# A change to a kernel

A Trainium2 kernel in raw Bass. Each change is traced through the code before it is run; then its result is given, and at the end why.

## The inputs

From the reference program:

~~~python
kernel_name = 'mk_macaron_d1_jaxref_r4_429858'
_drawn_inputs = setup_inputs
def setup_inputs(seed: int=0):
    np.random.seed(seed)
    _w = jnp.asarray
    def _L0_attn_setup():
        import jax, jax.numpy as jnp
        import numpy as np
        def _sin_rpe(Lq, d_model, dtype):
            inv_freq = 1.0 / 10000.0 ** (jnp.arange(0, d_model, 2, dtype=jnp.float32) / d_model)
            pos = jnp.arange(-(Lq - 1), Lq, dtype=jnp.float32)
            ang = pos[:, None] * inv_freq[None, :]
            emb = jnp.zeros((2 * Lq - 1, d_model), dtype=jnp.float32)
            emb = emb.at[:, 0::2].set(jnp.sin(ang)).at[:, 1::2].set(jnp.cos(ang))
            return emb.astype(dtype)
        def _rel_shift(x):
            B, H, Lq, Lr = x.shape
            xp = jnp.concatenate([jnp.zeros((B, H, Lq, 1), x.dtype), x], axis=-1)
            xp = xp.reshape(B, H, Lr + 1, Lq)
            return xp[:, :, 1:].reshape(B, H, Lq, Lr)[..., Lr - Lq:]
        key = jax.random.key(seed)
        ks = jax.random.split(key, 7)
        B, Lq, D, H = (1, 512, 256, 16)
        d_head = D // H
        s = 0.02
        return {'w': jax.random.normal(ks[0], (B, Lq, D), jnp.float32), 'Wq': jax.random.normal(ks[1], (D, D), jnp.float32) * s, 'Wk': jax.random.normal(ks[2], (D, D), jnp.float32) * s, 'Wv': jax.random.normal(ks[3], (D, D), jnp.float32) * s, 'Wr': jax.random.normal(ks[4], (D, D), jnp.float32) * s, 'u_bias': jax.random.normal(ks[5], (H, d_head), jnp.float32) * 0.02, 'v_bias': jax.random.normal(ks[6], (H, d_head), jnp.float32) * 0.02}
    _L0_attn_in = _L0_attn_setup()
    def _L0_ffn_setup():
        import jax, jax.numpy as jnp
        import numpy as np
        TOP_K = 2
        key = jax.random.key(seed)
        k1, k2, k3, k4 = jax.random.split(key, 4)
        B_, S, D = (4, 2048, 256)
        E, R = (8, 16)
        x = jax.random.normal(k1, (B_, S, D), dtype=jnp.float32)
        Wg = jax.random.normal(k2, (D, E), dtype=jnp.float32) * 0.02
        A = jax.random.normal(k3, (E, D, R), dtype=jnp.float32) * 0.02
        Bm = jax.random.normal(k4, (E, R, D), dtype=jnp.float32) * 0.02
        return {'x': x, 'Wg': Wg, 'A': A, 'B': Bm}
    _L0_ffn_in = _L0_ffn_setup()
    _d = {'L0_attn_w': _L0_attn_in['w'], 'L0_attn_Wq': _L0_attn_in['Wq'], 'L0_attn_Wk': _L0_attn_in['Wk'], 'L0_attn_Wv': _L0_attn_in['Wv'], 'L0_attn_Wr': _L0_attn_in['Wr'], 'L0_attn_u_bias': _L0_attn_in['u_bias'], 'L0_attn_v_bias': _L0_attn_in['v_bias'], 'L0_ffn_Wg': _L0_ffn_in['Wg'], 'L0_ffn_A': _L0_ffn_in['A'], 'L0_ffn_B': _L0_ffn_in['B']}
    _x0 = _d['L0_attn_w']
    _d['L0_attn_w'] = jax.random.normal(jax.random.fold_in(jax.random.key(seed), 1), (2, 2048, 256), dtype=_x0.dtype)
    del _x0
    return _d
def setup_inputs(seed=0):
    import zlib
    import numpy as np
    out = dict(_drawn_inputs(seed))
    spreads = {}
    factors = {'L0_attn_Wq': 8.0,
     'L0_attn_Wk': 8.0,
     'L0_attn_Wv': 7.583,
     'L0_attn_Wr': 8.0,
     'L0_attn_u_bias': 8.0,
     'L0_attn_v_bias': 8.0,
     'L0_ffn_Wg': 3.617,
     'L0_ffn_A': 3.114,
     'L0_ffn_B': 3.123}
    for name, (base, spread) in spreads.items():
        noise = np.random.default_rng([zlib.crc32(name.encode()), seed]).standard_normal(out[name].shape)
        drawn = base * np.exp(spread * noise) if base else spread * noise
        out[name] = jnp.asarray(drawn.astype(out[name].dtype))
    for name, factor in factors.items():
        out[name] = (out[name] * factor).astype(out[name].dtype)
    return out
~~~

## The kernel

This version passes the check below. Parts that the changes do not touch are left out, as marked.

~~~python
from contextlib import ExitStack
import concourse.bass as bass
from concourse import mybir
ALU = mybir.AluOpType
ACT = mybir.ActivationFunctionType
AX = mybir.AxisListType
F32 = mybir.dt.float32
BF16 = mybir.dt.bfloat16
U32 = mybir.dt.uint32
P = 128
Q_PARTS = (0, 0, 0, 1, 1, 2)
EPS = 1e-5
def build_program(nc, x, wq_t, wk_t, wv_t, wr_t, u_bias, bias_blocks, w_in, w_out, pos_t, ident, fold, iota, out):
    NB, L, D = x.shape
    E = iota.shape[2]
    ER = w_out.shape[0]
    R = ER // E
    H, DH = 16, D // 16
    KT = D // P
    NI = L // P
    NPOS = 2 * L
    WIN = L + P
    TG = 4
    GT = TG * P
    GB = L // GT
    NG = NB * GB
    HEADS = NB * H
    STACK = len(Q_PARTS) * DH
    VW = DH + 1
    SCALE = float(DH) ** -0.5
    NEG = -3.0e38
    BANK = 512
    assert (P, D, DH, KT, ER) == (128, 256, 16, 2, 128)
    ctx = ExitStack()
    with ctx:
        def sb(name, shape, dt=F32):
            return ctx.enter_context(nc.sbuf_tensor(name, shape, dt))
        def sem(name):
            return ctx.enter_context(nc.semaphore(name))
        def banks(c, tag):
            return [c.enter_context(nc.psum_tensor(f"bank{i}_{tag}", [P, BANK], F32)) for i in range(8)]
        qu_parts = nc.dram_tensor("qu_parts", (3, HEADS * DH, L), BF16, kind="Internal").ap()
        k_parts = nc.dram_tensor("k_parts", (3, HEADS * DH, L), BF16, kind="Internal").ap()
        pos_parts = nc.dram_tensor("pos_parts", (3, H * DH, NPOS), BF16, kind="Internal").ap()
        pos_bias_parts = nc.dram_tensor("pos_bias_parts", (3, H, NPOS), BF16, kind="Internal").ap()
        v_heads = nc.dram_tensor("v_heads", (HEADS, P, NI * VW), F32, kind="Internal").ap()
        x_one = nc.dram_tensor("x_one", (NB, L, D), F32, kind="Internal").ap()
        attended = nc.dram_tensor("attended", (HEADS, P, NI * DH), F32, kind="Internal").ap()
# ... lines 49 to 52 left out
        def token_tiles(ap):
            return ap.rearrange("b (n p) d -> p (b n) d", p=P)
        def by_head(ap):
            return ap.rearrange("p (h d) -> p h d", h=H)
        NORM_STEPS = 2 * TG + 1
        FFN_STEPS = NORM_STEPS + 3 * TG + 7
        LANES = 2
        NPAIR = GB // LANES
        def in_step(*lanes):
            while lanes:
                lanes = [lane for lane in lanes if next(lane, "ended") != "ended"]
        def two_banks(bank, lane):
            return bank[2 * lane:2 * lane + 2] * 2
        def ffn_buffers(c, banks_of_lane, tag):
            def s(name, shape, dt=F32):
                return c.enter_context(nc.sbuf_tensor(f"{name}_{tag}", shape, dt))
            return dict(
                bank=banks_of_lane,
                norm=s("normed", [P, TG, D]), norm_t=s("normed_t", [P, KT, GT]),
                stats=s("stats", [P, TG, 6]), mean_var=s("mean_var", [P, TG, 2]), rstd=s("rstd", [P, TG]),
                var=s("var", [P, TG]), root=s("root", [P, TG]),
                logits=s("logits", [P, TG, E]), top=s("top", [P, TG, 8]), top_i=s("top_i", [P, TG, 8], U32),
                top_f=s("top_f", [P, TG, 2]), diff=s("diff", [P, TG]), ex=s("ex", [P, TG]),
                den=s("den", [P, TG]), w=s("w_top", [P, 2, TG]), mask=s("mask", [P, 2, TG, E]),
                gate=s("gate", [P, TG, E]), hw=s("hw", [P, TG, ER]), hw_t=s("hw_t", [P, GT]))
        def ffn_sems(tag):
            names = ("var", "rooted", "normed", "norm_tp", "norm_t", "hidden", "diff", "exp", "gated", "gated_tp", "gated_t",
                     "ffn", "chain", "y")
            return {n: sem(f"{n}_{tag}") for n in names}
        def wait_apart(eng, semaphore, count):
            eng.wait_ge(semaphore, count)
            eng.nop(nofuse=True)
# ... lines 85 to 102 left out
        def pairs(one_bank, width):
            return one_bank[:, 0:2 * width].rearrange("p (t c) -> p t c", t=2)
        def root(act, B, S, no):
            act.wait_ge(S["var"], no)
            act.activation(B["root"][:, :], B["var"][:, :], ACT.Sqrt).then_inc(S["rooted"], 1)
# ... lines 108 to 167 left out
        def ffn_act(act, B, S, g, no):
            root(act, B, S, no)
            yield
            for kt in range(KT):
                act.wait_ge(S["norm_tp"], g * KT + (kt + 1))
                act.copy(B["norm_t"][:, kt, :], B["bank"][kt][:, :]).then_inc(S["norm_t"], 1)
            yield
            act.wait_ge(S["diff"], g + 1)
            act.activation(B["ex"][:, :], B["diff"][:, :], ACT.Exp).then_inc(S["exp"], 1)
            yield
            act.wait_ge(S["gated_tp"], g + 1)
            act.copy(B["hw_t"][:, :], B["bank"][0][:, :]).then_inc(S["gated_t"], 1)
        def transpose_normed(pe, B, transposed):
            for kt in range(KT):
                for t in range(TG):
                    last = pe.matmul(B["bank"][kt][:, t * P:(t + 1) * P], lhsT=B["norm"][:, t, kt * P:(kt + 1) * P],
                                     rhs=ident_sb[:, :], is_transpose=True, start=True, stop=True)
                last.then_inc(transposed, 1)
# ... lines 186 to 208 left out
        FT, RING = 4, 6
        GQ = FT * P
        QW = GQ + 16
        RUNS = ((0, 3), (3, 2), (5, 1))
        NLOAD = 16 * len(RUNS)
        def first_of_head(name, shape, dt=BF16):
            return ctx.enter_context(nc.sbuf_tensor(name, shape, dt))
# ... lines 216 to 224 left out
        def load_same(sp, dst, src, row, lo, n, loaded):
            for first, count in RUNS:
                part = Q_PARTS[first]
                sp.dma_start(dst[first * DH:(first + count) * DH, 0:n],
                             src[part:part + 1, bass.ds(row, DH), lo:lo + n].rearrange("s r n -> r s n")
                             .to_broadcast([DH, count, n]))\
                    .then_inc(loaded, 16)
        def load_apart(sp, dst, src, row, n, loaded, runs):
            for first, count in runs:
                sp.dma_start(dst[first * DH:(first + count) * DH, 0:n],
                             src[0:count, bass.ds(row, DH), 0:n].rearrange("s r n -> r s n")).then_inc(loaded, 16)
        def load_head_bias(sp, dst, head, loaded):
            sp.dma_start(dst[STACK:STACK + 3, :].rearrange("s (o n) -> s o n", o=1),
                         pos_bias_parts[:, bass.ds(head, 1), :]).then_inc(loaded, 16)
        def load_values(sp, dst, head, loaded):
            sp.dma_start(dst[:, :, :].rearrange("p t w -> p (t w)"),
                         v_heads[bass.ds(head, 1), :, :].rearrange("o p n -> p (o n)")).then_inc(loaded, 16)
        with ExitStack() as c1:
            def s1(name, shape, dt=F32):
                return c1.enter_context(nc.sbuf_tensor(name, shape, dt))
# ... lines 245 to 248 left out
            QB = 32
            blocks_sb = s1("blocks_sb", [P, 2, KT, QB])
            pos_sb = s1("pos_sb", [P, 2, KT, BANK])
            NPJ = 2 * KT
            NSPLIT = 2 * KT
            NPC = NPOS // BANK
            PER_BANK = P // QB
            ROUNDS = NG // LANES
            bank = banks(c1, "one")
            LB, LS = [], []
# ... lines 259 to 280 left out
            def chunks_in(slot):
                return len(range(slot, NPC, NSPLIT)) + (PER_BANK if slot == NPC % NSPLIT else 0)
            SPLIT_AT = 6
            SPLITS = list(range(SPLIT_AT, SPLIT_AT + NSPLIT))
            SLOTS = 18
            POS_SLOTS = (0, 0, 0, 0, 4, 8, 11, 14, 17)
            def pos_bank(m):
                return bank[4 + m]
            def bias_bank(lane):
                return bank[6 + lane]
            def by_round(first, first_slots, second, second_slots, positions):
                for i in range(ROUNDS + 1):
# ... lines 293 to 295 left out
                    for slot in range(SLOTS):
                        if i == 0:
                            for c, at in enumerate(POS_SLOTS):
                                if at == slot:
                                    positions(c)
                        for slots, lane in both:
                            if slot in slots:
                                next(lane, "ended")
            def batch_and_group(lane, i):
                return i // NPAIR, i % NPAIR * LANES + lane
            @block.sync
            def _(sp):
                def load_pos(c):
                    sp.dma_start(pos_sb[:, c % 2],
                                 pos_t[:, c * BANK:(c + 1) * BANK].rearrange("(k p) n -> p k n", p=P))\
                        .then_inc(pos_loaded[c % 2], 16)
                def store_pos(c):
                    for m, (B, S) in enumerate(zip(LB, LS)):
                        sp.wait_ge(S["part3"], c + 1)
                        sp.dma_start(pos_parts[:, m * P:(m + 1) * P, c * BANK:(c + 1) * BANK].rearrange("s r n -> r s n"),
                                     B["part"][:, c % NSPLIT]).then_inc(S["stored"][c % NSPLIT], 16)
                def store_pos_bias():
                    for lane, (B, S) in enumerate(zip(LB, LS)):
                        sp.wait_ge(S["part3"], NPC + 1)
                        for i in range(PER_BANK):
                            first = (lane * PER_BANK + i) * BANK
                            sp.dma_start(pos_bias_parts[:, :, first:first + BANK].rearrange("s h n -> h s n"),
                                         B["part"][i * QB:i * QB + H, NPC % NSPLIT])\
                                .then_inc(S["stored"][NPC % NSPLIT], 16)
# ... lines 325 to 335 left out
                def load_x(b):
                    sp.dma_start(x_all[:, b * NI:(b + 1) * NI, :], x[b].rearrange("(n p) d -> p n d", p=P))\
                      .then_inc(x_loaded[b], 16)
# ... lines 339 to 341 left out
                def positions(c):
                    if 1 < c < NPC:
                        for S in LS:
                            sp.wait_ge(S["projected"], c - 1)
                        load_pos(c)
                    if c < NB:
                        load_x(c)
                    if c:
                        store_pos(c - 1)
                    if c == NPC:
                        store_pos_bias()
                def store_values(B, S, i, b, q):
                    sp.wait_ge(S["v_out"], (i + 1) * TG)
                    sp.dma_start(v_heads[b * H:(b + 1) * H, :, q * (TG * VW):(q + 1) * (TG * VW)]
                                 .rearrange("h p n -> p h n"),
                                 B["v"][:, :, :, :].rearrange("p h t w -> p h (t w)")).then_inc(S["v_stored"], 16)
                def first(lane, i):
                    B, S = LB[lane], LS[lane]
                    b, q = batch_and_group(lane, i)
                    sp.wait_ge(S["y"], (i + 1) * TG)
                    sp.dma_start(token_tiles(x_one)[:, (b * GB + q) * TG:(b * GB + q + 1) * TG, :],
                                 B["x_one"][i % 2][:, :, :]).then_inc(S["x_one_stored"], 16)
                    yield
                def second(lane, i):
                    B, S = LB[lane], LS[lane]
                    b, q = batch_and_group(lane, i)
                    if lane == 0 and i == ROUNDS - 1:
                        load_first_head()
                    for j in range(NSPLIT):
                        if j == KT and i == ROUNDS - 1:
                            store_values(B, S, i, b, q)
                        if lane == LANES - 1 and i == ROUNDS - 1:
                            sp.wait_ge(part3_last, j + 1)
                        else:
# ... lines 376 to 383 left out
                def load_first_head():
# ... lines 385 to 388 left out
                    sp.wait_ge(q_padded, 2 * RING)
                    load_apart(sp, pos[0], pos_parts, 0, NPOS, head_pos_loaded[0], RUNS)
                    load_head_bias(sp, pos[0], 0, head_pos_loaded[0])
                    load_same(sp, q[0], qu_parts, 0, 0, QW, q_loaded[0])
                    load_apart(sp, ks[0], k_parts, 0, L, ks_loaded[0], RUNS)
                    for j in range(1, FT):
                        load_same(sp, q[j], qu_parts, 0, j * GQ, GQ if j == FT - 1 else QW, q_loaded[j])
# ... lines 396 to 403 left out
            def _(pe):
                def project_bias(c):
                    lane, i = c // PER_BANK, c % PER_BANK
                    for m, (B, S) in enumerate(zip(LB, LS)):
                        pe.wait_ge(S["proj_out"], c + 1)
                        last = pe.matmul(bias_bank(lane)[i * QB:(i + 1) * QB, :], lhsT=blocks_sb[:, 1, m, :],
                                         rhs=B["proj"][:, c % NPJ, :], start=(m == 0), stop=(m == KT - 1))
                    last.then_inc(biased, 1)
# ... lines 412 to 427 left out
                def first(lane, i):
                    B, S = LB[lane], LS[lane]
                    if i:
                        pe.wait_ge(S["y"], i * TG)
                    yield from ffn_pe(pe, B, S, i, w_in_sb, w_out_sb)
                def second(lane, i):
                    B, S = LB[lane]["second"], LS[lane]
# ... lines 435 to 465 left out
            def _(act):
# ... lines 467 to 485 left out
                def first(lane, i):
                    yield from ffn_act(act, LB[lane], LS[lane], i, i + 1)
                def second(lane, i):
                    B, S = LB[lane], LS[lane]
# ... lines 490 to 496 left out
                    def project_out(j):
                        act.wait_ge(S["projected"], i * NPJ + (NPC + j + 1))
                        act.copy(B["proj"][:, j, :], two["bank"][j % 2][:, :]).then_inc(S["proj_out"], 1)
                    def part_1(j):
                        act.wait_ge(S["proj_out"], i * NPJ + (NPC + j + 1))
                        act.wait_ge(S["stored"][j], 16 * (i + 1 + chunks_in(j)))
                        act.activation(B["part"][:, j, 0, :], B["proj"][:, j, :], ACT.Identity,
                                       scale=1.0 if j < KT else -1.0, bias=bias_sb[:, j:j + 1] if j < KT else 0.0)\
                            .then_inc(S["part1"], 1)
# ... lines 506 to 520 left out
                    yield
                    for t in range(TG):
                        act.wait_ge(S["v_projected"], 2 * i + (t // 2 + 1))
                        if t == 0:
                            act.wait_ge(S["v_stored"], 16 * (i + 1))
                        act.copy(B["v"][:, :, t, 0:DH], by_head(pairs(two["bank"][t // 2], D)[:, t % 2, :]))\
                           .then_inc(S["v_out"], 1)
                by_round(first, [1, 4, 8, 15], second, [1, 4, 5] + SPLITS + [SPLIT_AT + NSPLIT], positions)
            @block.vector
            def _(dve):
                def rest_1(B, S, number, slot, p, by, op):
                    dve.wait_ge(S["part1"], number + 1)
                    whole = B["proj"][:, p, :] if p is not None else bias_bank(LS.index(S))[:, :]
                    dve.scalar_tensor_tensor(B["rest"][:, slot, :], whole, by, B["part"][:, slot, 0, :],
                                             op, ALU.subtract).then_inc(S["rest1"], 1)
                for i in range(RING):
                    dve.memset(q[i][0:STACK, GQ:QW], 0.0).then_inc(q_padded, 1)
                    dve.memset(q[i][STACK:STACK + 3, :], 1.0).then_inc(q_padded, 1)
                dve.wait_ge(w_loaded, 16 * 11)
                dve.tensor_tensor(blocks_sb[:, 1, :, :], blocks_sb[:, 1, :, :], blocks_sb[:, 0, :, :], ALU.subtract)\
                   .then_inc(blocks_ready, 1)
                def positions(c):
                    for B, S in zip(LB, LS):
                        if c >= NSPLIT:
                            dve.wait_ge(S["part3"], c - NSPLIT + 1)
                        rest_1(B, S, c, c % NSPLIT, c % NPJ if c < NPC else None, -1.0, ALU.mult)
                def first(lane, i):
                    B, S = LB[lane], LS[lane]
                    b, q = batch_and_group(lane, i)
                    dve.wait_ge(x_loaded[b], 16)
                    yield from ffn_dve(dve, B, S, i, i * FFN_STEPS, i + 1,
                                       lambda t: by_head(x_all[:, b * NI + q * TG + t, :]),
                                       lambda t: by_head(B["x_one"][i % 2][:, t, :]), S["x_one_stored"])
                def second(lane, i):
                    B, S = LB[lane], LS[lane]
                    wait_apart(dve, S["y"], (i + 1) * TG)
                    yield from layer_norm(dve, B["second"], S["second"], i * NORM_STEPS, i + 1,
                                          lambda t: by_head(B["x_one"][i % 2][:, t, :]), S["normed2"])
                    yield
                    for j in range(NSPLIT):
                        dve.wait_ge(S["part3"], i * NSPLIT + (NPC + 1 + j - (NSPLIT - 1)) if i else NPC + 1)
                        rest_1(B, S, i * NSPLIT + (NPC + 1 + j), j, j,
                               bias_sb[:, j:j + 1] if j < KT else -1.0, ALU.add if j < KT else ALU.mult)
                        if lane == LANES - 1 and i == ROUNDS - 1:
                            dve.wait_ge(S["rest1"], i * NSPLIT + (NPC + 1 + j + 1))
                            dve.tensor_copy(B["part"][:, j, 1, :], B["rest"][:, j, :]).then_inc(part2_last, 1)
                            dve.wait_ge(part2_last, j + 1)
                            dve.tensor_tensor(B["part"][:, j, 2, :], B["rest"][:, j, :], B["part"][:, j, 1, :],
                                              ALU.subtract).then_inc(part3_last, 1)
                        yield
                by_round(first, list(range(4)) + list(range(5, 15)) + [SLOTS - 1], second, list(range(4)) + SPLITS,
                         positions)
            @block.gpsimd
            def _(pool):
                for B, S in zip(LB, LS):
                    pool.memset(B["v"][:, :, :, DH:VW], 1.0).then_inc(S["v_padded"], 1)
                def parts_2_and_3(B, S, number, slot):
                    wait_apart(pool, S["rest1"], number + 1)
                    pool.tensor_copy(B["part"][:, slot, 1, :], B["rest"][:, slot, :]).then_inc(S["part2"], 1)
                    pool.wait_ge(S["part2"], number + 1)
                    pool.tensor_tensor(B["part"][:, slot, 2, :], B["rest"][:, slot, :], B["part"][:, slot, 1, :],
                                       ALU.subtract).then_inc(S["part3"], 1)
                for c in range(NPC + 1):
                    for B, S in zip(LB, LS):
                        parts_2_and_3(B, S, c, c % NSPLIT)
                for i in range(ROUNDS):
                    for j in range(NSPLIT):
                        for B, S in zip(LB, LS[:-1] if i == ROUNDS - 1 else LS):
                            parts_2_and_3(B, S, i * NSPLIT + (NPC + 1 + j), j)
        QUAD, SRC = 32, 2
        MWIN = L + QUAD
        to_move = sb("to_move", [P, SRC * FT, MWIN])
        to_move_runs = to_move[:, :, :].rearrange("p t w -> p (t w)")
        x_again = to_move_runs[:, 0:NB * NI * D].rearrange("p (n d) -> p n d", d=D)
        attended_sb = to_move_runs[:, NB * NI * D:2 * NB * NI * D].rearrange("p (h t d) -> p h t d", h=HEADS, t=NI)
        x_again_loaded = [sem(f"x_one_loaded{b}") for b in range(NB)]
        assert 2 * NB * NI * D <= SRC * FT * MWIN and HEADS * NI * DH == NB * NI * D
        with ExitStack() as c2:
            def s2(name, shape, dt=F32):
                return c2.enter_context(nc.sbuf_tensor(name, shape, dt))
            def ps2(name, width):
                return c2.enter_context(nc.psum_tensor(name, [P, width], F32))
            CLUSTER = 4
            MOVE_ORDER = [CLUSTER * c + i for i in range(CLUSTER) for c in range(QUAD // CLUSTER)]
            DST, HALVES = 3, 2
            NK, NH = L // BANK, 2
            HALF = L // NH
            TILES, GROUPS = HEADS * NI, HEADS * NI // FT
            ITEMS = FT * NK + 1
            NT = 12 * NI
            FIRST, STEPS = 4, 2
            PAIR = NB * NI
            POS_AHEAD, AC_AHEAD = 11, 2
            PSL = 4
            assert FIRST + STEPS * NT < TILES - 3 * NI // 2 and NT % (FT * DST) == 0 and NT % (FT * RING) == 0 and NT % (2 * PAIR) == 0
            low = s2("low", [P, 16, NH])
            score = s2("score", [P, DST * FT, MWIN])
            ks.append(s2("ks1", [STACK, L], BF16))
            pos.append(s2("pos1", [STACK + 3, NPOS], BF16))
            vs.append(s2("vs1", [P, NI, VW]))
            prob_t = s2("prob_t", [P, PSL, BANK])
            acc_sb = s2("acc_sb", [P, FT * P])
            rden = s2("rden", [P, FT])
            head_out = s2("head_out", [P, 2, NI, DH])
            POS = [ps2(f"pos_bank{i}", BANK) for i in range(3)]
            AC = ps2("ac_bank", HALF)
            PT = [ps2(f"pt_bank{i}", BANK) for i in range(2)]
            ACC = ps2("acc_bank", FT * P)
            pos_loaded = head_pos_loaded
            output_stored = [sem(f"output_stored{u}") for u in range(2)]
            moved = [sem(f"moved{i}") for i in range(DST)]
            acc_zeroed = sem("acc_zeroed")
            pos_full, pos_out = sem("pos_full"), sem("pos_out")
            ac_full, added, exped = sem("ac_full"), sem("added"), sem("exped")
            turned, weighed = sem("turned"), sem("weighed")
            copied, copied_act = sem("copied"), sem("copied_act")
            acc_out, fin_full, fin_used, inverted = sem("acc_out"), sem("fin_full"), sem("fin_used"), sem("inverted")
            block = c2.enter_context(nc.Block())
            def tile_steps(eng, body, past):
                for k in range(FIRST):
                    body(0, k)
                with eng.Fori(0, STEPS) as step:
                    for k in range(FIRST, FIRST + NT):
                        body(step, k)
                for k in range(FIRST, TILES - STEPS * NT + past):
                    body(STEPS, k)
            def there(step, n, per_step=NT, total=TILES):
                return not isinstance(step, int) or 0 <= step * per_step + n < total
            def group_there(step, j):
                return there(step, j, NT // FT, GROUPS)
            def head_there(step, h):
                return there(step, h, NT // NI, HEADS)
            def tile(step, k):
                return step * NT + k
            def group(step, j):
                return step * (NT // FT) + j
            def use_of_q(step, j):
                return step * (NT // FT // RING) + j // RING
            def use_of_two(step, n, per_step):
                return step * (per_step // 2) + n // 2
            def wait_copied(eng, step, k, c):
                done, names = (copied_act, BY_ACT) if (k % FT, c) in BY_ACT else (copied, BY_DVE)
                eng.wait_ge(done, group(step, k // FT) * len(names) + (names.index((k % FT, c)) + 1))
            def use_of_dst(step, j):
                return step * (NT // FT // DST) + j // DST
            def slot(k):
                return k % (DST * FT)
            MADE_AT = (range(0), range(0, 6), range(6, 12), range(12, ITEMS))
            FOLD_AT = MADE_AT[0].stop
            ACT_COPIES = ((1, 3), (), (3,), (3,))
            COPIES = [(k, c) for k in range(FT) for c in range(NK)]
            BY_ACT = [(k, c) for k, c in COPIES if c in ACT_COPIES[k]]
            BY_DVE = [(k, c) for k, c in COPIES if c not in ACT_COPIES[k]]
            def fold_no(k):
                return (k - FT) // FT
            def ring(m):
                return POS[(m + (m >= FOLD_AT)) % 3]
            def made_at(k, h):
                items = MADE_AT[k % FT]
                middle = (items.start + items.stop) // 2
                return range(items.start, middle) if h == 0 else range(middle, items.stop)
            RUN = FT * MWIN - QUAD
            score_runs = score[:, :, :].rearrange("p t w -> p (t w)")
            @block.gpsimd
            def _(pool):
                def move(step, j):
                    wait_apart(pool, pos_out, group(step, j) * ITEMS + ITEMS)
                    if there(step, FT * (j - DST)):
                        wait_apart(pool, turned, tile(step, FT * (j - DST + 1)) * NK)
                    src, dst = j % SRC * FT, j % DST * FT
                    first = src * MWIN + QUAD - 1
                    for s in MOVE_ORDER:
                        pool.dma_start(score_runs[s::QUAD, dst * MWIN:dst * MWIN + RUN],
                                       to_move_runs[s::QUAD, first - s:first - s + RUN]).then_inc(moved[j % DST], 16)
                for j in range(DST):
                    move(0, j)
                with pool.Fori(0, STEPS) as step:
                    for j in range(DST, DST + NT // FT):
                        move(step, j)
                for j in range(DST, GROUPS - STEPS * (NT // FT)):
                    move(STEPS, j)
            @block.sync
            def _(sp):
                def head(step, h):
                    return h % NB * H + step * (NT // PAIR) + h // NB
                def load_q(step, j):
                    load_same(sp, q[j % RING], qu_parts, head(step, j // FT) * DH, j % FT * GQ,
                              GQ if j % FT == FT - 1 else QW, q_loaded[j % RING])
                def load_ks(step, h, runs):
                    load_apart(sp, ks[h % 2], k_parts, head(step, h) * DH, L, ks_loaded[h % 2], runs)
                def load_pos(step, pair, runs):
                    load_apart(sp, pos[pair % 2], pos_parts, (step * (NT // PAIR) + pair) * DH, NPOS, pos_loaded[pair % 2], runs)
                def load_pos_bias(step, pair):
                    load_head_bias(sp, pos[pair % 2], step * (NT // PAIR) + pair, pos_loaded[pair % 2])
                def load_vs(step, h):
                    load_values(sp, vs[h % 2], head(step, h), vs_loaded[h % 2])
                def store(step, h):
                    sp.dma_start(attended[bass.ds(head(step, h), 1), :, :].rearrange("o p n -> p (o n)"),
                                 head_out[:, h % 2].rearrange("p t d -> p (t d)")).then_inc(output_stored[h % 2], 16)
                POS_RUN_AT = (4, 7, 10)
                KS_FIRST, KS_RUN_AT, VS_AT = 13, (0, 2, 5), 9
                def positions_made(step, k):
                    wait_apart(sp, pos_full, group(step, k // FT) * ITEMS + (k % FT + 1) * NK + (k % FT == FT - 1))
                def contents_made(step, k):
                    wait_apart(sp, ac_full, tile(step, k) * NH + NH)
                def body(step, k):
                    if isinstance(step, int) and tile(step, k) == TILES - 4:
                        load_stage_two()
                    j = k // FT + RING - 1
                    if k % FT == 1 and group_there(step, j):
                        if k >= FT:
                            contents_made(step, k - 2)
                        load_q(step, j)
                    pair = k // PAIR + 1
                    if k % PAIR in POS_RUN_AT and there(step, pair * PAIR):
                        if k % PAIR == POS_RUN_AT[0]:
                            positions_made(step, k + POS_AHEAD)
                        load_pos(step, pair, [RUNS[POS_RUN_AT.index(k % PAIR)]])
                        if k % PAIR == POS_RUN_AT[-1]:
                            load_pos_bias(step, pair)
                    at = (k + NI - KS_FIRST) % NI
                    h = (k + NI - KS_FIRST) // NI + 1
                    if at in KS_RUN_AT and h > 1 and head_there(step, h):
                        if at == 0:
                            contents_made(step, k + AC_AHEAD)
                        load_ks(step, h, [RUNS[KS_RUN_AT.index(at)]])
                    h = k // NI + 1
                    if k % NI == VS_AT and head_there(step, h):
                        wait_apart(sp, weighed, tile(step, k) * NK)
                        load_vs(step, h)
                    h = (k - 3) // NI - 1
                    if k % NI == 3 and head_there(step, h):
                        wait_apart(sp, fin_used, group(step, (h + 1) * FT))
                        store(step, h)
                def load_stage_two():
                    for d in range(DST):
                        sp.wait_ge(moved[d], 16 * QUAD * len(range(d, GROUPS, DST)))
                    for b in range(NB):
                        sp.wait_ge(output_stored[b], 16 + 16 * (HEADS // 2 - 1))
                    for b in range(NB):
                        sp.dma_start(x_again[:, b * NI:(b + 1) * NI, :], token_tiles(x_one)[:, b * NI:(b + 1) * NI, :])\
                          .then_inc(x_again_loaded[b], 16)
                        sp.dma_start(attended_sb[:, b * H:(b + 1) * H - 1].rearrange("p h t d -> p h (t d)"),
                                     attended[b * H:(b + 1) * H - 1].rearrange("h p n -> p h n"))\
                          .then_inc(x_again_loaded[b], 16)
                for u in range(2):
                    sp.sem_inc(output_stored[u], 16)
                for j in range(FT, RING - 1):
                    load_q(0, j)
                load_ks(0, 1, RUNS)
                tile_steps(sp, body, 4)
                for u in range(2):
                    sp.wait_ge(output_stored[u], 16 * (HEADS // 2) + 16)
            @block.tensor
            def _(pe):
                def quads(dst, col, step, k, first, width):
                    u, i = k // PAIR % 2, k % NI
                    for row in range(0, P, QUAD):
                        moves = P - QUAD - row
                        split = min(max((i + 1) * P - moves - first, 0), width)
                        at = (NI - 1 - i) * P + moves + first
                        for lo, hi, ahead in ((0, split, 0), (split, width, 1)):
                            if hi > lo:
                                q0 = i % FT * P + row + ahead
                                last = pe.matmul(dst[row:row + QUAD, col + lo:col + hi],
                                                 lhsT=q[k // FT % RING][:, q0:q0 + QUAD],
                                                 rhs=pos[u][:, at + lo:at + hi], start=True, stop=True)
                    return last
                def positions(step, j, m):
                    number = group(step, j) * ITEMS + m
                    k, c = j * FT + m // NK, m % NK
                    if m == 0:
                        pe.wait_ge(q_loaded[j % RING], use_of_q(step, j) * NLOAD + NLOAD)
                    if m == 0 and k % PAIR == 0:
                        pe.wait_ge(pos_loaded[k // PAIR % 2], use_of_two(step, k // PAIR, NT // PAIR) * (NLOAD + 16) + (NLOAD + 16))
                    if m == FOLD_AT + 2:
                        i = j - POS_AHEAD // FT - 2
                        if group_there(step, i):
                            pe.wait_ge(fin_used, group(step, i) + 1)
                    elif m == FOLD_AT or m == FOLD_AT + 1:
                        if j or not isinstance(step, int):
                            pe.wait_ge(pos_out, number - 1)
                    elif j or m > 2 or not isinstance(step, int):
                        pe.wait_ge(pos_out, number - 2)
                    if m < ITEMS - 1:
                        last = quads(ring(m), 0, step, k, c * BANK, BANK)
                    else:
                        for f in range(FT):
                            last = quads(ring(m), f * QUAD, step, j * FT + f, L, QUAD)
                    last.then_inc(pos_full, 1)
                def fold(step, k):
                    j = fold_no(k)
                    pe.wait_ge(acc_out, group(step, j) + 1)
                    if there(step, k + 1 + POS_AHEAD):
                        pe.wait_ge(pos_out, group(step, (k + 1 + POS_AHEAD) // FT) * ITEMS + (FOLD_AT - 2))
                    else:
                        pe.wait_ge(pos_out, GROUPS * ITEMS)
                        pe.wait_ge(fin_used, group(step, j))
                    for f in range(FT):
                        last = pe.matmul(POS[FOLD_AT % 3][:, f * VW:(f + 1) * VW],
                                         lhsT=acc_sb[:, f * P:(f + 1) * P], rhs=fold_sb[:, 0:VW], start=True, stop=True)
                    last.then_inc(fin_full, 1)
                def content(step, k, h):
                    u, i = k // NI % 2, k % NI
                    if h == 0 and k % NI == 0:
                        pe.wait_ge(ks_loaded[u], use_of_two(step, k // NI, NT // NI) * NLOAD + NLOAD)
                    if k or h:
                        pe.wait_ge(added, tile(step, k) * NH + h)
                    for c in range(HALF // BANK):
                        first = h * HALF + c * BANK
                        last = pe.matmul(AC[:, c * BANK:(c + 1) * BANK],
                                         lhsT=q[k // FT % RING][0:STACK, i % FT * P:(i % FT + 1) * P],
                                         rhs=ks[u][:, first:first + BANK], start=True, stop=True)
                    last.then_inc(ac_full, 1)
                def turn(step, k, c):
                    if c % 2 == 0:
                        pe.wait_ge(exped, tile(step, k) * NH + (c // 2 + 1))
                    if c > 1:
                        wait_copied(pe, step, k, c - 2)
                    elif there(step, k - 1):
                        wait_copied(pe, step, k - 1, c + 2)
                    for t in range(4):
                        last = pe.matmul(PT[c % 2][:, t * P:(t + 1) * P],
                                         lhsT=score[:, slot(k), c * BANK + t * P:c * BANK + (t + 1) * P],
                                         rhs=ident_sb[:, :], is_transpose=True, start=True, stop=True)
                    last.then_inc(turned, 1)
                def weigh(step, k, c):
                    f = k % FT
                    if c == 0 and k % NI == 0:
                        pe.wait_ge(vs_loaded[k // NI % 2], use_of_two(step, k // NI, NT // NI) * 16 + 16)
                    if c == 0 and f == 0 and there(step, k - FT):
                        pe.wait_ge(acc_out, group(step, k // FT))
                    elif c == 0 and k == 0:
                        pe.wait_ge(acc_zeroed, 1)
                    wait_copied(pe, step, k, c)
                    for t in range(4):
                        last = pe.matmul(ACC[t * QUAD:t * QUAD + VW, f * P:(f + 1) * P],
                                         lhsT=vs[k // NI % 2][:, 4 * c + t, :], rhs=prob_t[:, c, t * P:(t + 1) * P],
                                         start=(c == 0), stop=(c == NK - 1))
                    last.then_inc(weighed, 1)
                def body(step, k):
                    n = k + POS_AHEAD
                    for h in range(2):
                        if there(step, k):
                            turn(step, k, 2 * h)
                            turn(step, k, 2 * h + 1)
                        weighs = k - 1 + h
                        if there(step, weighs):
                            weigh(step, weighs, 2 - 2 * h)
                            weigh(step, weighs, 3 - 2 * h)
                        if there(step, n):
                            for m in made_at(k, h):
                                positions(step, n // FT, m)
                        if h and k % FT == 0 and group_there(step, fold_no(k)):
                            fold(step, k)
                        if there(step, k + AC_AHEAD + h):
                            content(step, k + AC_AHEAD + h, 1 - h)
                pe.wait_ge(q_padded, 2 * RING)
                for j in range((POS_AHEAD + 1) // FT):
                    for m in range(ITEMS):
                        positions(0, j, m)
                for k in range(AC_AHEAD):
                    for h in range(NH):
                        content(0, k, h)
                content(0, AC_AHEAD, 0)
                tile_steps(pe, body, 2)
            @block.scalar
            def _(act):
                act.sem_inc(fin_full, 1)
                def take(step, j, m):
                    if m == 0 and group_there(step, j - SRC):
                        act.wait_ge(moved[(j - SRC) % DST], use_of_dst(step, j - SRC) * (16 * QUAD) + 16 * QUAD)
                    act.wait_ge(pos_full, group(step, j) * ITEMS + (m + 1))
                    at, f, c = j % SRC * FT, m // NK, m % NK
                    if m < ITEMS - 1:
                        act.copy(to_move[:, at + f, c * BANK:(c + 1) * BANK], ring(m)[:, :]).then_inc(pos_out, 1)
                    else:
                        act.copy(to_move[:, at:at + FT, L:MWIN],
                                 ring(m)[:, 0:FT * QUAD].rearrange("p (f w) -> p f w", w=QUAD)).then_inc(pos_out, 1)
                def exponential(step, k, h):
                    if h == 0:
                        act.wait_ge(added, tile(step, k) * NH + NH)
                    cols = score[:, slot(k), h * HALF:(h + 1) * HALF]
                    act.activation(cols, cols, ACT.Exp, bias=low[:, slot(k), NH - 1:NH], scale=-1.0)\
                        .then_inc(exped, 1)
                def copy(step, k, c):
                    act.wait_ge(turned, tile(step, k) * NK + (c + 1))
                    if there(step, k - 1):
                        act.wait_ge(weighed, tile(step, k - 1) * NK + (c + 1))
                    act.copy(prob_t[:, c, :], PT[c % 2][:, :]).then_inc(copied_act, 1)
                def sums_out(step, k):
                    j = (k - FT) // FT
                    act.wait_ge(weighed, tile(step, k) * NK)
                    act.wait_ge(fin_full, group(step, j) + 1)
                    act.copy(acc_sb[:, :], ACC[:, :]).then_inc(acc_out, 1)
                def body(step, k):
                    n = k + POS_AHEAD
                    if there(step, k + 1):
                        exponential(step, k + 1, 0)
                    if k % FT == 0 and group_there(step, k // FT - 1):
                        sums_out(step, k)
                    for h in range(2):
                        if there(step, n):
                            for m in made_at(k, h):
                                take(step, n // FT, m)
                        if h == 0 and there(step, k) and 1 in ACT_COPIES[k % FT]:
                            copy(step, k, 1)
                        if h == 0 and there(step, k + 1):
                            exponential(step, k + 1, 1)
                        if h == 0 and there(step, k) and NK - 1 in ACT_COPIES[k % FT]:
                            copy(step, k, NK - 1)
                for j in range((POS_AHEAD + 1) // FT):
                    for m in range(ITEMS):
                        take(0, j, m)
                for h in range(NH):
                    exponential(0, 0, h)
                tile_steps(act, body, 1)
            @block.vector
            def _(dve):
                def add(step, k, h):
                    if h == 0 and k % FT == 0:
                        dve.wait_ge(moved[k // FT % DST], use_of_dst(step, k // FT) * (16 * QUAD) + 16 * QUAD)
                    if h:
                        dve.wait_ge(added, tile(step, k) * NH + h)
                    wait_apart(dve, ac_full, tile(step, k) * NH + (h + 1))
                    cols = score[:, slot(k), h * HALF:(h + 1) * HALF]
                    dve.tensor_tensor_reduce(cols, AC[:, :], cols, SCALE,
                                             low[:, slot(k), h - 1:h] if h else -NEG, ALU.add, ALU.min,
                                             low[:, slot(k), h:h + 1]).then_inc(added, 1)
                def copy(step, k, c):
                    dve.wait_ge(turned, tile(step, k) * NK + (c + 1))
                    if there(step, k - 1):
                        dve.wait_ge(weighed, tile(step, k - 1) * NK + (c + 1))
                    dve.tensor_copy(prob_t[:, c, :], PT[c % 2][:, :]).then_inc(copied, 1)
                def finish(step, k):
                    j, h = (k - FT - 1) // FT, (k - FT - 1) // NI
                    dve.wait_ge(fin_full, group(step, j) + 2)
                    fin = POS[FOLD_AT % 3][:, 0:FT * VW].rearrange("p (f w) -> p f w", w=VW)
                    dve.reciprocal(rden[:, :], fin[:, :, DH]).then_inc(inverted, 1)
                    if j % FT == 0:
                        dve.wait_ge(output_stored[h % 2], use_of_two(step, h, NT // NI) * 16 + 16)
                    dve.wait_ge(inverted, group(step, j) + 1)
                    dve.tensor_tensor(head_out[:, h % 2, j % FT * FT:j % FT * FT + FT, :], fin[:, :, 0:DH],
                                      rden[:, :].rearrange("p (f o) -> p f o", o=1).to_broadcast([P, FT, DH]),
                                      ALU.mult).then_inc(fin_used, 1)
                def body(step, k):
                    n = k + AC_AHEAD
                    if k % FT == 1 and group_there(step, (k - FT - 1) // FT):
                        finish(step, k)
                    if there(step, n):
                        add(step, n, 0)
                    for h in range(NH):
                        if h and there(step, n):
                            add(step, n, 1)
                        for c in (2 * h, 2 * h + 1):
                            if there(step, k) and c not in ACT_COPIES[k % FT]:
                                copy(step, k, c)
                dve.memset(ACC[:, :], 0.0).then_inc(acc_zeroed, 1)
                for k in range(AC_AHEAD):
                    for h in range(NH):
                        add(0, k, h)
                tile_steps(dve, body, 3)
        with ExitStack() as c3:
            def s3(name, shape):
                return c3.enter_context(nc.sbuf_tensor(name, shape, F32))
            LANES2 = GB
            bank = banks(c3, "two")
            LB = [dict(ffn_buffers(c3, two_banks(bank, lane), f"two{lane}"), y=s3(f"y_sb{lane}", [P, TG, D]))
                  for lane in range(LANES2)]
            GROUPS_DONE = NB * NPAIR
            LS = [dict(LS[lane] if lane < LANES else ffn_sems(f"two{lane}"), y_stored=sem(f"y_stored{lane}"),
                       done=GROUPS_DONE if lane < LANES else 0) for lane in range(LANES2)]
            w_in_sb, w_out_sb = s3("w_in_sb2", [P, KT, E + ER]), s3("w_out_sb2", [P, D])
            def apart(lane):
                return dict(norm=s3(f"normed_b{lane}", [P, TG, D]), stats=s3(f"stats_b{lane}", [P, TG, 6]),
                            mean_var=s3(f"mean_var_b{lane}", [P, TG, 2]), rstd=s3(f"rstd_b{lane}", [P, TG]),
                            var=s3(f"var_b{lane}", [P, TG]), root=s3(f"root_b{lane}", [P, TG]))
            LB2 = [LB, [dict(B, **apart(lane)) for lane, B in enumerate(LB)]]
            LS2 = [LS, [dict(S, chain=sem(f"chain_b{lane}")) for lane, S in enumerate(LS)]]
            LN_STEPS, FFN_TO_GATED = 5, 10
            assert NB == 2
            def steps(lanes, count=None):
                if count is None:
                    in_step(*lanes)
                else:
                    for _ in range(count):
                        for lane in lanes:
                            next(lane)
# ... lines 1009 to 1030 left out
            def _(pe):
                def group(B, S, b):
                    if b:
                        pe.wait_ge(S["y"], (S["done"] + b) * TG)
                    yield from ffn_pe(pe, B, S, S["done"] + b, w_in_sb, w_out_sb)
                pe.wait_ge(w_loaded2, 16 * 2)
                for b in range(NB):
                    in_step(*(group(B, S, b) for B, S in zip(LB2[b], LS2[b])))
            @block.scalar
            def _(act):
                lanes = [[ffn_act(act, B, S, S["done"] + b, S["done"] + b + 1) for B, S in zip(LB2[b], LS2[b])]
                         for b in range(NB)]
                steps(lanes[0], 3)
                steps(lanes[1], 1)
                steps(lanes[0])
                steps(lanes[1])
            @block.vector
            def _(dve):
                def group(lane, b):
                    B, S = LB2[b][lane], LS2[b][lane]
                    base = (0 if b else S["done"] * FFN_STEPS) + TG
                    def x_tile(t):
                        return by_head(x_all[:, b * NI + lane * TG + t, :])
                    for t in range(TG):
                        dve.tensor_tensor(x_tile(t), x_tile(t), attended_sb[:, b * H:(b + 1) * H, lane * TG + t, :],
                                          ALU.add).then_inc(S["chain"], 1)
                    yield
                    wait_apart(dve, S["chain"], base)
                    yield from ffn_dve(dve, B, S, S["done"] + b, base, S["done"] + b + 1, x_tile, lambda t: by_head(B["y"][:, t, :]),
                                       S["y_stored"])
# ... lines 1061 to 1069 left out
def position_table(length, width):
    import numpy as np
    power = 10000.0 ** (np.arange(0, width, 2) / width)
    inv_freq = np.float32(1.0) / power.astype(np.float32)
    angle = np.arange(-(length - 1), length, dtype=np.float32)[:, None] * inv_freq[None, :]
    table = np.zeros((2 * length - 1, width), np.float32)
    table[:, 0::2], table[:, 1::2] = np.sin(angle), np.cos(angle)
    rows = np.concatenate([table[length - 1:], np.zeros((1, width), np.float32), table[:length - 1]])
    return np.ascontiguousarray(rows.T)
def bias_blocks(u_bias, v_bias):
    import numpy as np
    heads, width = u_bias.shape
    per_tile = 128 // width
    out = np.zeros((128, 2, heads // per_tile, 32), np.float32)
    for i, bias in enumerate((u_bias, v_bias)):
        for h in range(heads):
            row = h % per_tile * width
            out[row:row + width, i, h // per_tile, h] = bias[h]
    return out.reshape(128, -1)
def kernel(**inputs):
# ... lines 1090 to 1097 left out
    fold = np.tile(np.eye(32, dtype=np.float32), (4, 1))
# ... lines 1099 to 1110 left out
    args = {n: nc.dram_tensor(n, a.shape, mybir.dt.from_np(a.dtype), kind="ExternalInput").ap()
            for n, a in arrays.items()}
    out = nc.dram_tensor("out", x.shape, F32, kind="ExternalOutput").ap()
# ... lines 1114 to 1117 left out
~~~

## The check

Each version is built for the chip and then run in the instruction-level simulator with its race detector on. The run must end, and the outputs must be finite and agree with the reference within bounds. A version can fail by a data race, a semaphore race, a deadlock, NaN or inf, wrong values, a read of memory that it has not written, or a refusal by the build. The simulator fills memory that was never written with NaN and refuses most reads of bytes that still belong to an earlier tile.

## Change 1, to the kernel above

~~~diff
--- before.py
+++ after.py
@@ -718,7 +718,7 @@
                     sp.dma_start(attended[bass.ds(head(step, h), 1), :, :].rearrange("o p n -> p (o n)"),
                                  head_out[:, h % 2].rearrange("p t d -> p (t d)")).then_inc(output_stored[h % 2], 16)
                 POS_RUN_AT = (4, 7, 10)
-                KS_FIRST, KS_RUN_AT, VS_AT = 13, (0, 2, 5), 9
+                KS_FIRST, KS_RUN_AT, VS_AT = 13, (5, 9, 11), 9
                 def positions_made(step, k):
                     wait_apart(sp, pos_full, group(step, k // FT) * ITEMS + (k % FT + 1) * NK + (k % FT == FT - 1))
                 def contents_made(step, k):
@@ -740,9 +740,9 @@
                             load_pos_bias(step, pair)
                     at = (k + NI - KS_FIRST) % NI
                     h = (k + NI - KS_FIRST) // NI + 1
-                    if at in KS_RUN_AT and h > 1 and head_there(step, h):
-                        if at == 0:
-                            contents_made(step, k + AC_AHEAD)
+                    if at in KS_RUN_AT and head_there(step, h):
+                        if at == KS_RUN_AT[0] and h > 1:
+                            contents_made(step, k - at + AC_AHEAD)
                         load_ks(step, h, [RUNS[KS_RUN_AT.index(at)]])
                     h = k // NI + 1
                     if k % NI == VS_AT and head_there(step, h):
@@ -767,7 +767,6 @@
                     sp.sem_inc(output_stored[u], 16)
                 for j in range(FT, RING - 1):
                     load_q(0, j)
-                load_ks(0, 1, RUNS)
                 tile_steps(sp, body, 4)
                 for u in range(2):
                     sp.wait_ge(output_stored[u], 16 * (HEADS // 2) + 16)
~~~

### Trace

1. Hunks in order.
   - Hunk 1: `KS_RUN_AT` goes from (0, 2, 5) to (5, 9, 11). It moves the loads into `ks[0]`/`ks[1]`, counted by `ks_loaded`.
   - Hunk 2: the guard `h > 1` moves from the load to the wait. The wait fires at `at == KS_RUN_AT[0]`, with argument `k - at + AC_AHEAD` on `ac_full`.
   - Hunk 3: the up-front `load_ks(0, 1, RUNS)` goes.

2. Constants: L = 2048, NI = 16, HEADS = 32, TILES = 512, FT = 4, RING = 6, NT = 192, STEPS = 2, AC_AHEAD = 2, NLOAD = 48. On sync, `at` = (k+3)%16 and `h` = (k+3)//16 + 1. So the runs fall at k%16 = 2, 6, 8. Before, they fell at 13, 15 and 18 for the same head.

3. Is head 1 still loaded whole after hunk 3? k=2 lies in the FIRST part (k = 0..3, step 0): at=5, h=1, RUNS[0]. Then k=6 and k=8, in the first loop trip, give at=9 and 11, h=1, RUNS[1] and RUNS[2]. All three go to `ks[1]`, row `head(0,1)*DH` = 256, exactly as the removed call did. Three increments of 16 make 48, which `content` for tile 16 awaits: use_of_two(0,1,12)*48+48 = 48. Nothing is missing.

4. Does head 1 need a wait that `h > 1` skips? `ks[1]` is new in this block, its first reader is content of tile 16, and the removed load had no wait either because no earlier reader exists in the block. At loop trip step=1, however, k=6 and k=8 also have h=1, though they mean global head 13. Their first run is k=194 of step 0: at=197%16=5, h=13, which waits `contents_made(step, 191)`. Runs two and three follow that wait on the same sync stream, so they are covered. k=2 itself never appears inside the loop, so no unguarded first run recurs.

5. Middle trip, is the wait the right tile? k=18: at=5, h=2, buffer `ks[0]`; the wait is for tile 18-5+2 = 15, `ac_full` >= 32. Head 0 uses tiles 0..15 of `ks[0]`, and `last.then_inc(ac_full, 1)` sits on the matmul. The Trainium skill's TensorE page says matmuls complete in program order and its PSUM page that an engine-attached increment fires on completion, so all reads by head 0 are finished. Head 2 then lands at k=18, 22, 24.

6. Addresses across the step: `head(0,13)` = 16+6 = 22 and `head(1,1)` = 16+6+0 = 22. All three runs of global head 13 read the same rows, and buffer parity holds because 12 heads per step is even. Counts: use_of_two adds 6 per step, and each buffer gets 6 heads per step.

7. Tail, step=2, k=4..131. k=6 and 8 finish head 25, begun at k=194 of step 1 (`head_there` is true for a register step). The last head is 31: h=7 at k=98, 102, 104. At k=114, h=8 gives 24+8=32, refused by `head_there`. Nothing is half loaded.

8. Can sync now hang, since loads come later? PE first needs tile 16 in `content(16, 0)` at its body k=13, h=1. Before sync reaches k=8 it waits at k=4 for `positions_made(step, 15)`, value 3*17+17 = 68, produced in PE body k=4 (n=15), and at k=5 for contents of tile 3. Both precede PE body 13.

9. Steady state: head 2 is needed at PE body 29. Sync waits up to k=24: k=18 content 15 (PE body 13), k=19 `fin_used` >= 4 (DVE finish at k=17, fold in PE body 16), and k=21 content 19. All precede body 29. For an odd head: head 3 is needed at PE body 45; sync crosses k=36 waiting for tile 47's positions, made in PE body 36, and k=35 needs DVE k=33, before loads at 38 and 40. The `weighed` wait at k%16 = 9 comes after the third run. No cycle appears.

10. Can increments of two heads mix on `ks_loaded[u]`? Head 4's first run to `ks[0]` (k=50) waits for content of tile 47, later than the PE wait for head 2's 48 increments at tile 32. Each wait therefore sees only full sets. The DMA page's warning about two in-flight transfers sharing a semaphore is met by waiting for all three.

11. `load_first_head` is partly left out, but `load_apart(sp, ks[0], k_parts, 0, L, ks_loaded[0], RUNS)` is printed, so head 0 is provided. Space, shapes and engines are unchanged.

12. The riskiest access is the overwrite of `ks[h % 2]` by the unguarded runs at loop k=6 and k=8. It is closed by `contents_made(step, k - at + AC_AHEAD)` at k=194 one trip earlier. The loads stay ahead of their consumers with no cycle; the forecast is a pass.

Verdict before the run: it passes the check (chance of passing: 94 in 100).

### Result

The version passed the check.

## Why change 1 passed

A near version deadlocked:

~~~text
DeadlockException: Deadlock detected!
simulate(): machine quiescent with 6 timeline(s) still parked — deadlock:
  Core 0: PE waits for SP, SP waits for DVE, DVE waits for PE.
  The program has branches, so an instruction said to be still to come may never run.
  Core 0: PE is stuck at I-57303 (FusedRegOps, just before kernel.py:831): ks_loaded1 (Sem109) is 304 and must be >= 336. SP I-6153 (DMACopy, kernel.py:234) adds 16 on each pass of its loop, and SP is stuck in that loop at I-6036; 24 more instructions would add to it.
[cut]
~~~

From that version to this one:

~~~diff
--- before.py
+++ after.py
@@ -741,6 +741,6 @@
                     at = (k + NI - KS_FIRST) % NI
                     h = (k + NI - KS_FIRST) // NI + 1
-                    if at in KS_RUN_AT and h > 1 and head_there(step, h):
-                        if at == KS_RUN_AT[0]:
+                    if at in KS_RUN_AT and head_there(step, h):
+                        if at == KS_RUN_AT[0] and h > 1:
                             contents_made(step, k - at + AC_AHEAD)
                         load_ks(step, h, [RUNS[KS_RUN_AT.index(at)]])
@@ -768,5 +768,4 @@
                 for j in range(FT, RING - 1):
                     load_q(0, j)
-                load_ks(0, 1, RUNS)
                 tile_steps(sp, body, 4)
                 for u in range(2):
~~~

The delicate place is the load guard inside the `Fori` body. With runs at (5, 9, 11), the k = 6 and k = 8 bodies have h = 1. In trip 0 that is head 1. In trip 1 it is head 13, whose first run was issued at k = 194 of trip 0. The rule, from the code: a loop body is traced once, so a test on the local `h` skips the load in every trip.

`if at in KS_RUN_AT and head_there(step, h):` keeps those two loads. Head 1 then gets its three runs at k = 2, 6 and 8, so `load_ks(0, 1, RUNS)` has to go.

The near version had `h > 1` in that guard. Heads 1 to 11 (odd) give 6 × 48 = 288, and head 13's first run gives 304. PE asks for 6 × 48 + 48 = 336, which matches the message exactly: `ks_loaded1` "is 304 and must be >= 336". The missing 32 are the two skipped runs. SP and DVE then stall behind PE.

Before the change, (0, 2, 5) put the loop's runs at k = 13 up to 194, all with h from 2 to 13, so the same guard skipped nothing in the loop. The overwrite is closed by `contents_made(step, k - at + AC_AHEAD)` before each first run into a used buffer.

On a chip. No chip run of this version is shown, and a pass in the simulator leaves that open.

The trace in hindsight. The forecast was right. Steps 3 and 4 decided it: three increments for head 1, and loop k = 6 and 8 read as head 13 in the next trip. Step 8 is false in "produced in PE body k=4 (n=15)": `MADE_AT[0]` is `range(0)`, so the 68th item, group 3's last, comes in body k = 3 (n = 14). Step 9 is false in the same way in "tile 47's positions, made in PE body 36": group 11 ends in body 35. Both true bodies are earlier, so the conclusion of no cycle stands. Step 11 used a printed line of a partly omitted function. The pass settles steps 8 and 9's doubt about a hang in the simulator.

To carry over. When a prefetch split into several loads is moved so that it straddles a loop's trip boundary, check that guards on local indices still issue every part in every trip, and recount the semaphore's total at the next trip's first wait.
